# A change to a kernel

A Trainium2 kernel in raw Bass. Each change is traced through the code before it is run; then its result is given, and at the end why.

## The inputs

From the reference program:

~~~python
kernel_name = 'mk_gnn_ffn_d1_gnn_r64_172ed7'
~~~

The reference program's inputs, by name, type and shape:

~~~text
x: float32 [128, 768]
src: int32 [4096]
dst: int32 [4096]
L0_gnn_W1: float32 [768, 6144]
L0_gnn_a_src1: float32 [8, 768]
L0_gnn_a_dst1: float32 [8, 768]
L0_gnn_b1: float32 [6144]
L0_gnn_W2: float32 [6144, 768]
L0_gnn_a_src2: float32 [1, 768]
L0_gnn_a_dst2: float32 [1, 768]
L0_gnn_b2: float32 [768]
L0_ffn_Wg: float32 [768, 8]
L0_ffn_bg: float32 [8]
L0_ffn_W1: float32 [8, 768, 3072]
L0_ffn_b1: float32 [8, 3072]
L0_ffn_W2: float32 [8, 3072, 768]
L0_ffn_b2: float32 [8, 768]
L0_ffn_Wv: float32 [768]
L0_ffn_bv: float32 []
L0_ffn_Wm: float32 [768]
L0_ffn_bm: float32 []
L0_ffn_Wo: float32 [2, 768]
L0_ffn_bo: float32 [768]
L0_ffn_bk_scale: float32 []
~~~

## The kernel

This version passes the check below. Parts that the changes do not touch are left out, as marked.

~~~python
import concourse.bass as bass
from concourse import mybir
from contextlib import ExitStack
P = 128
N = 128
D = 768
HEADS = 8
EDGES = 4096
EXPERTS = 8
HID = 3072
KT = D // P
HB = D // 2
QU = HID // D
CAP = 64
# ... lines 15 to 19 left out
EPS = 1e-5
# ... lines 21 to 34 left out
WIDE = HID // 2
BANK = 512
CHUNKS = KT
DOWN = 2 * QU
# ... lines 39 to 45 stand in the diff
    ALU, ACT = mybir.AluOpType, mybir.ActivationFunctionType
    AX = mybir.AxisListType.X
    V, S, G, T = nc.vector, nc.scalar, nc.gpsimd, nc.tensor
    ctx = ExitStack()
    with ctx:
        ctx.enter_context(nc.allow_non_contiguous_dma(reason="the gate's columns, 768 words each"))
        def sem(name):
            return ctx.enter_context(nc.semaphore(name))
# ... lines 54 to 61 left out
        def place(name, shape, dt=f32):
            t = nc.alloc_sbuf_tensor_at(name, shape, dt, offset=top[0])
            top[0] += size(shape, dt)
            return t
        def region(tenants):
            first, end, got = top[0], top[0], []
            for tensors in tenants:
                top[0] = first
                got += [place(*t) for t in tensors]
                end = max(end, top[0])
            top[0] = end
# ... lines 73 to 76 left out
        x_sb = place("x_sb", [P, D])
        src_hot, dst_hot, early_rows, eluT, _ = region([
            [("src_hot", [P, 8, P], bf16), ("dst_hot", [P, 8, P], bf16), ("early_rows", [1, 3, 2, D])],
            [("eluT", [P, (HEADS - 1) * KT, P]), ("gap", [P, D])]])
# ... lines 81 to 89 left out
        chunks = [nc.alloc_sbuf_tensor_at(f"chunk{i}", [P, HID], f32, offset=moe_base + at)
                  for i, at in enumerate(chunk_at)]
        lowers = [nc.alloc_sbuf_tensor_at(f"lower{i}", [P, 3, D], f32, offset=moe_base + at)
                  for i, at in enumerate(lower_at)]
# ... lines 94 to 117 left out
        gb2_rows, stage_rows, extra0 = region([
            [("gb2_rows", [P, 2, D]), ("stage_rows", [1, 2, D])],
            [("extra0", [P, HID])]])
        chunks_on = [extra0, extra1] + chunks[0:4]
        x1 = place("x1", [P, D])
        xc, xT, att2_rows, upper = region([[("xc", [P, D]), ("xT", [P, KT, P])], [("att2_rows", [P, 2, D])],
                                           [("upper", [P, WIDE])]])
        xn, eluT_end = region([[("xn", [P, D])], [("eluT_end", [P, KT, P])]])
        (att_e, att_p, att_T, elu_y, elu_e, spare, h2_sb, wide_i, wide, gathered, biased, hidden, y_sb,
         place_now) = region([
             [("att_e", [P, GROUP, P]), ("att_p", [P, GROUP, P]), ("att_T", [P, GROUP, P]),
              ("elu_y", [P, 2, 3, P]), ("elu_e", [P, 2, 3, P])],
             [("spare", [P, 3, GROUP, P]), ("h2_sb", [P, D])],
             [("wide_i", [P, 2, P], i32), ("wide", [P, 2, P])],
             [("gathered", [P, KT, CAP]), ("biased", [P, 2, 3, 2, CAP]),
              ("hidden", [P, QU, 3, 2, CAP]), ("y_sb", [P, HB]), ("place_now", [P, CAP])]])
# ... lines 134 to 136 left out
        free_f = place("free_f", [P, P])
        part_f = place("part_f", [P, 1])
        ident = place("ident", [P, P])
        ident_b = place("ident_b", [P, P], bf16)
        later = place("later", [P, P])
        slot_no = place("slot_no", [P, 2, CAP])
        wv_half = place("wv_half", [P, HB])
        ones = place("ones", [P, P])
        gb1_T = place("gb1_T", [P, 3, 2 * HEADS])
        b1_T = place("b1_T", [P, EXPERTS + 1, QU * KT])
        b1_over = place("b1_over", [P, EXPERTS, QU * KT])
# ... lines 148 to 161 stand in the diff
        prob = place("prob", [P, EXPERTS])
        hot_tile = place("hot", [P, EXPERTS])
        hot = hot_tile[:, :]
        hot_top = place("hot_top", [P, EXPERTS])
        hot_T = place("hot_T", [EXPERTS, P])
        mask_bias, place_top = region([[("mask_bias", [P, P])], [("place_top", [P, P])]])
        best8 = place("best8", [P, EXPERTS])
        rank = place("rank", [P, EXPERTS + 2])
        over = place("over", [P, EXPERTS])
# ... lines 171 to 187 left out
        to_nodes = place("to_nodes", [CH, P])
        assert top[0] <= nc.sbuf_usable_end, (top[0], nc.sbuf_usable_end)
        ps = ctx.enter_context(nc.psum_tensor("ps", [P, 8, 512], f32))
# ... lines 191 to 196 stand in the diff
        mean_ready, mean_spread = sem("mean_ready"), sem("mean_spread")
        moe_in = [sem(f"moe_in{i}") for i in range(LOADS)]
        lead_in = [sem(f"lead_in{i}") for i in range(LOADS)]
        up_done = sem("up_done")
        used = sem("used")
        x_based = sem("x_based")
# ... lines 203 to 208 left out
        iota_done, pool_ones = sem("iota_done"), sem("pool_ones")
        dve_step = sem("dve_step")
        consts = sem("consts")
# ... lines 212 to 218 stand in the diff
        alpha_used = sem("alpha_used")
        att_scores, att_shift, att_exp = sem("att_scores"), sem("att_shift"), sem("att_exp")
# ... lines 221 to 229 stand in the diff
        score_ready, score_turned, thr_ready, thr_done = (sem("score_ready"), sem("score_turned"),
                                                          sem("thr_ready"), sem("thr_done"))
        upper_ready = sem("upper_ready")
        turned, biased_ready, gelu_done = sem("turned"), sem("biased_ready"), sem("gelu_done")
        y_ready, scattered, bias_added = sem("y_ready"), sem("scattered"), sem("bias_added")
        place_ready, place_turned, place_T_ready = (sem("place_ready"), sem("place_turned"),
                                                    sem("place_T_ready"))
        gather_done, gathered_ready = sem("gather_done"), sem("gathered_ready")
# ... lines 238 to 243 left out
        def elu_part(first, n):
            end = (HEADS - 1) * KT
            return eluT[:, first:first + n, :] if first < end else eluT_end[:, first - end:first - end + n, :]
        def used_after(r):
            return GNN_HALVES + LOADS * r
        def blocks(t):
            return t.rearrange("p (b c) -> p b c", b=2)
        block = ctx.enter_context(nc.Block())
        @block.sync
        def _(sp):
            def gnn_half(n):
                unit, half = n // 2, n % 2
                if unit < HEADS:
                    rows_ = gw1[half * 3 * P:(half + 1) * 3 * P, unit * D:(unit + 1) * D]
                else:
                    at = (unit - HEADS) * D + half * 3 * P
                    rows_ = gw2[at:at + 3 * P, :]
                return rows_.rearrange("(k p) c -> p k c", p=P)
            def load_small():
                for target, view in (
# ... lines 264 to 266 left out
                    (b2_sb[BO_ROW:BO_ROW + 1, :], bo),
                        (gate_w[:, :, 0:EXPERTS], wg.rearrange("(k p) e -> p k e", p=P)),
                        (gate_w[:, :, EXPERTS:EXPERTS + 1], wm.rearrange("(k p) e -> p k e", p=P)),
                        (gate_b[:, 0:EXPERTS], bg.to_broadcast([P, EXPERTS])),
                        (gate_b[:, EXPERTS:EXPERTS + 1], bm.to_broadcast([P, 1])),
                        (bv_c[:, :], bv.to_broadcast([P, 1])),
                        (bk_c[:, :], bks.to_broadcast([P, 1])),
                        (wv_half[0:CAP, :], wv[:, 0:HB].to_broadcast([CAP, HB])),
                        (wv_half[CAP:P, :], wv[:, HB:D].to_broadcast([CAP, HB]))):
                    sp.dma_start(target, view).then_inc(small_in, 16)
            sp.dma_start(x_sb[:, :], x).then_inc(x_in, 16)
# ... lines 278 to 285 left out
            def load_round(r, e, first=0):
                for i in range(first, LOADS):
                    sp.wait_ge(used, used_after(r - 1) + i + 1 - first)
                    load(r, e, i, moe_in, chunks_on, lowers_on)
            for n in range(GNN_HALVES):
# ... lines 291 to 297 left out
                if n == 1:
                    for j, vectors in enumerate((gas1, gad1)):
                        sp.dma_start(early_rows[0:1, :, j, :], vectors[0:EARLY, :].unsqueeze(0)).then_inc(early_in, 16)
# ... lines 301 to 314 left out
                if n == 25:
                    sp.wait_ge(x_based, 1)
# ... lines 317 to 336 left out
            sp.dma_start(out, xc[:, :]).then_inc(out_done, 16)
            sp.wait_ge(out_done, 16)
        @block.gpsimd
        def _(pool):
# ... lines 341 to 354 left out
            pool.wait_ge(var_ready, 1)
            pool.wait_ge(pool_ones, 1)
            G.tensor_tensor(col(RSTD), col(VAR), half_pow[:, :], ALU.pow).then_inc(rstd_ready, 1)
# ... lines 358 to 379 left out
            pool.wait_ge(var_ready, 2)
            G.tensor_tensor(col(RSTD), col(VAR), half_pow[:, :], ALU.pow).then_inc(rstd_ready, 1)
# ... lines 382 to 389 left out
            for at in range(2):
                for row, sign in ((0, 1.0), (1, 1.0), (2, -1.0), (3, -1.0)):
                    first = 4 * row + 2 * at + row % 2
                    G.memset(cf_w[:, at, first::16], sign)
# ... lines 394 to 401 left out
            G.tensor_tensor(wo_rows[:, 1, :], wo_rows[:, 1, :], minus_bk[:, :].to_broadcast([P, D]),
                            ALU.mult).then_inc(rows_scaled, 1)
        @block.scalar
        def _(act):
            act.dma_start(edges_i[:, 0, :], src.rearrange("(p j) -> p j", p=P)).then_inc(edges_in, 16)
            act.dma_start(edges_i[:, 1, :], dst.rearrange("(p j) -> p j", p=P)).then_inc(edges_in, 16)
            S.preload_act_table(ACT.Exp)
            act.wait_ge(x_in, 16)
            S.activation(xc[:, HB:D], x_sb[:, HB:D], ACT.Identity, accum_out=col(HALFSUM)).then_inc(half_summed, 1)
            def take_head(h):
                act.wait_ge(used, 2 * (h + 1))
                b = 2 * (h % 2)
                S.activation(blocks(h_sb[:, h, :]), ps[:, b:b + 2, 0:HB], ACT.Identity,
                             scale=col(RSTD)).then_inc(h_ready, 1)
            def exponents(a, n):
                act.wait_ge(att_shift, a + 1)
                S.activation(att_p[:, 0:n, :], att_e[:, 0:n, :], ACT.Exp).then_inc(att_exp, 1)
            def elu_exponent(k):
                act.wait_ge(elu_in, k + 1)
                S.activation(elu_e[:, k % 2, :, :], elu_e[:, k % 2, :, :], ACT.Exp).then_inc(elu_exp, 1)
# ... lines 422 to 425 left out
            S.copy(gb1_T[:, :, :].rearrange("p k g -> p (k g)"), ps[:, 4, 0:HEADS * KT])
            S.copy(b1_T[:, 0:EXPERTS, :].rearrange("p e (g k) -> p k (e g)", k=3),
# ... lines 428 to 437 left out
            take_head(7)
            exponents(1, GROUP)
            for k in range(8, 16):
# ... lines 441 to 456 stand in the diff
            def round_(r, first=False):
                def take_upper(s):
                    act.wait_ge(up_done, 3 * r + s + 1)
                    S.copy(upper[:, s * BANK:(s + 1) * BANK], ps[:, s, 0:BANK]).then_inc(upper_ready, 1)
                def gelu(q):
                    act.wait_ge(biased_ready, QU * r + q + 1)
                    S.activation(hidden[:, q, :, :, :], biased[:, q % 2, :, :, :],
                                 ACT.Gelu_apprx_tanh).then_inc(gelu_done, 1)
                if not first:
                    take_y(r)
                act.wait_ge(place_turned, r + 1)
                S.copy(place_T[:, :], ps[:, 5, HB:512]).then_inc(place_T_ready, 1)
# ... lines 469 to 472 left out
            def take_y(n):
                act.wait_ge(used, used_after(n))
                S.copy(y_sb[:, :], ps[:, 4, 0:HB]).then_inc(y_ready, 1)
            round_(0, first=True)
# ... lines 477 to 481 left out
            S.activation(wo_rows[:, 0, :], wo_rows[:, 0, :], ACT.Identity, scale=bk_c[:, :]).then_inc(rows_scaled, 1)
# ... lines 483 to 485 left out
        def _(dve):
            steps = [0]
            def step(ins):
                steps[0] += 1
                ins.then_inc(dve_step, 1)
                dve.wait_ge(dve_step, steps[0])
            dve.wait_ge(iota_done, 2)
            V.tensor_copy(free_f[:, :], free_i[:, :])
            V.memset(ones[:, :], 1.0)
            V.memset(rank[:, EXPERTS + 1:EXPERTS + 2], 0.0)
            step(V.tensor_copy(part_f[:, :], part_i[:, :]))
            V.tensor_scalar(later[:, :], free_f[:, :], part_f[:, :], None, ALU.is_gt)
            V.tensor_scalar(ident_b[:, :], free_f[:, :], part_f[:, :], None, ALU.is_equal)
            V.tensor_scalar(e8[:, :], free_f[:, 0:EXPERTS], -float(EXPERTS), None, ALU.add)
            for copy in range(2):
                V.tensor_scalar(slot_no[:, copy, :], free_f[:, 0:CAP], 1.0, None, ALU.add)
            V.tensor_scalar(ident[:, :], free_f[:, :], part_f[:, :], None, ALU.is_equal).then_inc(consts, 1)
            dve.wait_ge(consts, 1)
            def take_mean(i):
                V.tensor_scalar(col(MEAN), col(SUM), col(HALFSUM), 1.0 / D, ALU.add, ALU.mult).then_inc(mean_ready, 1)
                dve.wait_ge(mean_ready, i)
            def normalise(source, i):
                V.tensor_scalar(xc[:, :], source[:, :], col(MEAN), None, ALU.subtract).then_inc(xc_ready, 1)
                dve.wait_ge(xc_ready, i)
                step(V.tensor_tensor_reduce(out=xn[:, :], in0=xc[:, :], in1=xc[:, :], scale=1.0, scalar=0.0,
                                            op0=ALU.mult, op1=ALU.add, accum_out=col(SS)))
                V.tensor_scalar(col(VAR), col(SS), 1.0 / D, EPS, ALU.mult, ALU.add).then_inc(var_ready, 1)
            def take_xT():
                dve.wait_ge(mean_spread, 1)
                step(V.tensor_copy(mean_row[:, :], ps[:, 4, 0:P]))
                for half in range(2):
                    dve.wait_ge(xT_done, half + 1)
                    V.tensor_tensor(xT[:, 3 * half:3 * half + 3, :],
                                    ps[:, 5 + half, 0:HB].rearrange("p (k t) -> p k t", k=3),
                                    mean_row[:, :].unsqueeze(1).to_broadcast([P, 3, P]),
                                    ALU.subtract).then_inc(xT_first, 1)
            dve.wait_ge(x_in, 16)
            step(V.reduce_sum(col(SUM), x_sb[:, 0:HB], AX))
# ... lines 524 to 526 left out
            normalise(x_sb, 1)
            dve.wait_ge(edges_in, 32)
            step(V.tensor_copy(edges_f[:, :, :], edges_i[:, :, :]))
            def hot_edges(c):
                if c:
                    dve.wait_ge(hot_used, c)
                for j, target in ((0, src_hot), (1, dst_hot)):
                    last = V.tensor_tensor(target[:, :, :], free_f[:, :].unsqueeze(1).to_broadcast([P, 8, P]),
# ... lines 535 to 546 stand in the diff
                step(V.tensor_scalar(mask_bias[:, :], ps[:, 7, 0:P], 0.0, NEG, ALU.is_equal, ALU.mult))
            def head_alpha(h):
                dve.wait_ge(h_ready, h + 1)
                dve.wait_ge(spread, h + 1)
                for j in range(2):
                    dot = V.tensor_tensor_reduce(out=xc[:, :], in0=h_sb[:, h, :], in1=att_rows[:, h % 2, j, :],
                                                 scale=1.0, scalar=0.0, op0=ALU.mult, op1=ALU.add,
                                                 accum_out=alpha[:, j, h:h + 1])
# ... lines 555 to 558 left out
            def attention(a, n, dst_alpha, turned_at):
# ... lines 560 to 563 left out
                step(V.tensor_tensor(p, R, dst_alpha.unsqueeze(2).to_broadcast(shape), ALU.add))
                step(V.scalar_tensor_tensor(out=e, in0=p, scalar=0.2, in1=p, op0=ALU.mult, op1=ALU.max))
                step(V.tensor_tensor(e, e, mask_bias[:, :].unsqueeze(1).to_broadcast(shape), ALU.add))
                step(V.reduce_max(col(MX, n), e, AX))
                V.tensor_tensor(e, e, col(MX, n).unsqueeze(2).to_broadcast(shape), ALU.subtract).then_inc(att_shift, 1)
                dve.wait_ge(att_exp, a + 1)
                step(V.tensor_tensor(p, p, counts[:, :].unsqueeze(1).to_broadcast(shape), ALU.mult))
                step(V.reduce_sum(col(SS, n), p, AX))
                step(V.reciprocal(col(RS, n), col(SS, n)))
                V.tensor_tensor(p, p, col(RS, n).unsqueeze(2).to_broadcast(shape), ALU.mult).then_inc(att_prob, 1)
                dve.wait_ge(att_turned, a + 1)
                V.tensor_copy(att_T[:, 0:n, :].rearrange("p h s -> p (h s)"), turned_at).then_inc(att_ready, 1)
            def elu(k):
# ... lines 577 to 581 left out
                step(V.tensor_tensor(y, ps[:, 5 + k % 2, 0:HB].rearrange("p (j t) -> p j t", j=3),
                                     gb1_T[:, :, k].unsqueeze(2).to_broadcast(shape), ALU.add))
# ... lines 584 to 587 left out
            def elu_out(k):
                dve.wait_ge(elu_exp, k + 1)
                V.scalar_tensor_tensor(out=elu_part(3 * k, 3), in0=elu_e[:, k % 2, :, :], scalar=-1.0,
                                       in1=elu_y[:, k % 2, :, :], op0=ALU.add, op1=ALU.add).then_inc(elu_ready, 1)
# ... lines 592 to 601 left out
            step(V.tensor_scalar(shifted[:, 3:4], shifted[:, 0:1], -1.0, float(CH - 1), ALU.mult, ALU.add))
            V.tensor_scalar(to_forward[:, 0:CH], free_f[:, 0:CH], shifted[:, 0:1], None, ALU.is_equal)
            V.tensor_scalar(to_back[:, BACK:CP], free_f[:, 0:CH], shifted[:, 3:4], None, ALU.is_equal)
            V.tensor_scalar(step_mask[:, :], free_f[:, 0:CL], shifted[:, 1:2], None, ALU.is_equal)
            V.tensor_scalar(own_chunk[:, :], free_f[0:CP, 0:CH], shifted[0:CP, 2:3], CHUNK_SCALE,
                            ALU.is_equal, ALU.mult)
            V.tensor_scalar(direction[:, 0:1], part_f[0:CP, :], float(CH), None, ALU.is_lt)
            V.tensor_scalar(direction[:, 1:2], part_f[0:CP, :], float(BACK), None, ALU.is_ge)
            V.tensor_scalar(to_chunks[:, :], wide[0:2, 1, 0:CP], part_f[0:2, :], None, ALU.is_equal)
            V.tensor_scalar(turn_back[:, :], free_f[0:CP, 0:CH], part_f[0:CP, :], None, ALU.add)
            step(V.tensor_scalar(to_nodes[:, :], wide[0:CH, 0, :], part_f[0:CH, :], None, ALU.is_equal))
            V.tensor_scalar(turn_back[:, :], turn_back[:, :], float(CP - 1), None, ALU.is_equal)
# ... lines 614 to 622 left out
            for h in range(4):
# ... lines 624 to 626 left out
                    elu(2 * h + 1)
                if h == 2:
                    elu(6)
# ... lines 630 to 636 stand in the diff
            elu_out(15)
            def dot2(j, b):
                return V.tensor_tensor_reduce(out=elu_e[:, b, :, :].rearrange("p k t -> p (k t)"), in0=ps[:, b, 0:HB],
                                              in1=att2_rows[:, j, b * HB:(b + 1) * HB], scale=1.0, scalar=0.0,
                                              op0=ALU.mult, op1=ALU.add, accum_out=alpha2[:, j, b:b + 1])
            dve.wait_ge(spread, HEADS + 2)
            V.tensor_scalar(att_e[:, 1, :], mask_bias[:, :], -1.0, None, ALU.mult)
            V.tensor_scalar(att2_rows[:, :, :], att2_rows[:, :, :], -1.0, None, ALU.mult).then_inc(rows_turned, 1)
            dve.wait_ge(rows_turned, 1)
# ... lines 646 to 656 left out
            step(V.tensor_scalar(p, ps[:, 4, 0:P], alpha2[:, 1, 0:1], alpha2[:, 1, 1:2], ALU.add, ALU.add))
# ... lines 658 to 660 left out
            V.tensor_tensor_reduce(out=p, in0=p, in1=counts[:, :], scale=1.0, scalar=0.0, op0=ALU.mult,
                                   op1=ALU.add, accum_out=col(SS)).then_inc(att_prob, 1)
            dve.wait_ge(att_prob, 3)
# ... lines 664 to 703 stand in the diff
            step(V.tensor_scalar(route_f[:, 0:1], route_f[:, 0:1], float(ROUNDS), None, ALU.add))
            V.tensor_copy(route[:, :], route_f[:, :]).then_inc(route_ready, 1)
            dve.wait_ge(gate_exp, 1)
            V.reduce_sum(col(SS), prob[:, :], AX)
            step(V.tensor_scalar(col(SCORE), col(SCORE), 1.0, None, ALU.add))
            V.reciprocal(col(SCORE), col(SCORE)).then_inc(score_ready, 1)
            step(V.reciprocal(col(TOPP), col(SS)))
            V.tensor_scalar(hot_top[:, :], hot, col(TOPP), None, ALU.mult)
            V.tensor_scalar(place_top[:, :], slot_no[:, :, :].rearrange("p a j -> p (a j)"), rank[:, 0:1],
                            col(TOPP), ALU.is_equal, ALU.mult).then_inc(top_ready, 1)
            def take_gathered(r_done, bank):
# ... lines 715 to 725 stand in the diff
            step(V.match_replace(out=score_row[:, 1, :], in_to_replace=top16[:, 0:8],
                                 in_values=score_row[:, 0, :], imm_value=-1.0))
            V.max(top16[:, 8:16], score_row[:, 1, :]).then_inc(thr_ready, 1)
            dve.wait_ge(small_in, 16 * SMALL)
            V.tensor_scalar(minus_bk[:, :], bk_c[:, :], -1.0, None, ALU.mult).then_inc(minus_ready, 1)
            step(V.tensor_tensor_reduce(out=best8[:, :], in0=over[:, :], in1=rank[:, 0:EXPERTS], scale=1.0,
                                        scalar=0.0, op0=ALU.mult, op1=ALU.add, accum_out=rank[:, 8:9]))
            step(V.tensor_scalar(rank[:, 8:9], rank[:, 8:9], -float(CAP), None, ALU.add))
# ... lines 734 to 739 stand in the diff
                V.tensor_scalar(own_step[:, :], step_mask[:, :], keep[:, :], None, ALU.mult)
            def round_(r, first=False):
                def add_bias(q):
                    dve.wait_ge(turned, QU * r + q + 1)
                    if not (first and q < 2):
                        dve.wait_ge(gelu_done, QU * r + q - 1)
                    V.tensor_tensor(biased[:, q % 2, :, :, :],
                                    ps[:, q, 0:HB].rearrange("p (k b j) -> p k b j", k=3, b=2),
                                    b1_T[:, bass.ds(r, 1), :]
                                    .rearrange("p o (b q k) -> p q k (o b)", b=2, q=QU)[:, q]
                                    .unsqueeze(3).to_broadcast([P, 3, 2, CAP]),
                                    ALU.add).then_inc(biased_ready, 1)
# ... lines 752 to 762 stand in the diff
                add_bias(3)
            round_(0, first=True)
            dve.wait_ge(route_ready, 1)
# ... lines 766 to 769 left out
            V.tensor_tensor_reduce(out=blocks(xc[:, :]), in0=ps[:, 6:8, 0:HB], in1=blocks(wv_row[:, :]),
                                   scale=1.0, scalar=0.0, op0=ALU.mult, op1=ALU.add,
                                   accum_out=col(VSUM)).then_inc(first_dot, 1)
            dve.wait_ge(first_dot, 1)
            V.tensor_scalar(col(VBASE), col(VSUM), bv_c[:, :], None, ALU.add)
            dve.wait_ge(used, used_after(rounds))
            V.tensor_tensor_reduce(out=xc[:, 0:HB], in0=ps[:, 4, 0:HB], in1=wv_half[:, :], scale=1.0,
                                   scalar=0.0, op0=ALU.mult, op1=ALU.add, accum_out=col(VSLOT)).then_inc(last_dot, 1)
            dve.wait_ge(last_placed, 1)
            V.scalar_tensor_tensor(out=v_steps[:, :], in0=ps[:, 3, 0:1].to_broadcast([P, CL]), scalar=col(VBASE),
                                   in1=step_mask[:, :], op0=ALU.add, op1=ALU.mult).then_inc(v_ready, 1)
# ... lines 781 to 783 left out
            for i in range(CL):
                n = 4 * (CL + 1 - i)
                step(V.tensor_tensor(cf_t[:, 0:n], cf_w[:, i + 1, 4:4 + n], cf_w[:, i, 0:n], ALU.subtract))
                step(V.scalar_tensor_tensor(out=cf_w[:, i + 2, 0:n], in0=cf_w[:, i + 1, 0:n],
                                            scalar=cf_v[:, i:i + 1], in1=cf_t[:, 0:n], op0=ALU.mult, op1=ALU.add))
            V.tensor_tensor(cf_m[:, :, :].rearrange("p c (a b) -> p c a b", a=2),
                            cf_w[:, CL:CL + 2, 0:8].unsqueeze(1).to_broadcast([CP, CH, 2, 8]),
                            own_chunk[:, :].unsqueeze(2).unsqueeze(3).to_broadcast([CP, CH, 2, 8]),
# ... lines 792 to 797 left out
            for c in range(1, GC):
                before = mm[:, :, 0] if c == 1 else cf_pre[:, c - 1]
                for b in range(2):
                    last = V.tensor_tensor(cf_px[:, :, :, b, :], mm[:, :, c],
                                           before[:, :, :, 2 * b].unsqueeze(2).to_broadcast([2, GC, 4, 4]), ALU.mult)
# ... lines 803 to 809 left out
            for g in range(GC - 1):
                step(V.tensor_tensor(cf_x[:, :, :], cf_pre[:, GC - 1, g],
                                     starts[:, g, 0].unsqueeze(1).to_broadcast([2, 4, 4]), ALU.mult))
                step(V.reduce_sum(starts[:, g + 1, 0], cf_x[:, :, :], AX))
            for c in range(GC - 1):
                last = V.tensor_tensor(cf_sx[:, :, c], mm[:, :, 0] if c == 0 else cf_pre[:, c],
                                       starts[:, :, 0].unsqueeze(2).to_broadcast([2, GC, 4, 4]), ALU.mult)
# ... lines 817 to 821 left out
            V.tensor_tensor(cf_s[:, :, :], cf_s[:, :, :], cf_n[:, :].unsqueeze(2).to_broadcast([2, CH, 4]),
                            ALU.mult).then_inc(cf_ready, 1)
            dve.wait_ge(cf_moved, 2)
            step(V.tensor_tensor(cf_p[:, :, :], ps[0:CP, 5, 0:4 * CH].rearrange("p (c m) -> p c m", c=CH),
                                 own_chunk[:, :].unsqueeze(2).to_broadcast([CP, CH, 4]), ALU.mult))
            step(V.reduce_sum(cf_b[:, :], cf_p[:, :, :].rearrange("p c m -> p m c"), AX))
            step(V.tensor_tensor(cf_y[:, :, :, :], cf_w[:, 1:CL + 2, 0:8].rearrange("p s (a b) -> p s a b", a=2),
                                 cf_b[:, :].unsqueeze(1).unsqueeze(1).to_broadcast([CP, CL + 1, 2, 4]), ALU.mult))
# ... lines 830 to 836 left out
            step(V.tensor_tensor(cf_a[:, :, 1], cf_q[:, 2, :, 0], cf_q[:, 2, :, 1], ALU.subtract))
# ... lines 838 to 858 left out
            V.scalar_tensor_tensor(out=xc[:, :], in0=wo_rows[:, 1, :], scalar=feats[:, 1:2], in1=xc[:, :],
                                   op0=ALU.mult, op1=ALU.add).then_inc(final_ready, 1)
        @block.tensor
        def _(pe):
# ... lines 863 to 921 left out
            def head_down(h, halves=(0, 1)):
                for half in halves:
                    pe.wait_ge(elu_ready, 2 * h + half + 1)
# ... lines 925 to 933 left out
            def last_head_down(h):
                for b in range(2):
                    for half in range(2):
                        n = 2 * (HEADS + h) + half
                        if b == 0:
                            pe.wait_ge(elu_ready, 2 * h + half + 1)
# ... lines 940 to 949 left out
            def turn_biases():
                pe.wait_ge(small_in, 16 * SMALL)
                for k in range(3):
                    T.transpose(ps[:, 4, 16 * k:16 * (k + 1)], gb1_rows[:, k * P:(k + 1) * P], ident[0:16, 0:16])
                for k in range(3):
                    last = T.transpose(ps[:, 4, 192 + 64 * k:256 + 64 * k], b1_rows[:, k:HB:3], ident[0:64, 0:64])
# ... lines 956 to 1015 left out
            pe.wait_ge(rows_turned, 1)
            T.matmul(ps[:, 4, 0:P], ident[:, :], att_e[:, 1, :], start=True, stop=False)
            pe.wait_ge(dots2_half, 1)
            T.matmul(ps[:, 4, 0:P], alpha2[:, 0, 0:1].to_broadcast([P, P]), ident[:, :], start=False, stop=False)
            stay_warm(WARM[2])
# ... lines 1021 to 1035 stand in the diff
            stay_warm(WARM[5], 0)
            for half in range(2):
# ... lines 1038 to 1044 stand in the diff
                    pe.wait_ge(xT_second, 1)
                last = T.matmul(ps[:, 7, 0:EXPERTS + 1], xT[:, k, :], gate_w[:, k, :], start=(k == 0),
# ... lines 1047 to 1071 stand in the diff
                    T.matmul(ps[:, 6 + b, 0:HB], hot_T[:, :], b2_sb[0:EXPERTS, b * HB:(b + 1) * HB],
                             start=True, stop=True)
            def round_(r, first=False):
                upper_homes, lower_homes = (chunks, lowers) if first else (chunks_on, lowers_on)
                def landed(i):
                    if first:
# ... lines 1078 to 1080 left out
                def up(k):
                    landed(k)
                    for s in range(3):
                        for b in range(2):
                            at = b * WIDE + s * BANK
                            last = T.matmul(ps[b * CAP:(b + 1) * CAP, s, 0:BANK], gathered[:, k, :],
                                            upper_homes[k][:, at:at + BANK], start=(k == 0), stop=(k == KT - 1))
                        if k == KT - 1 and s < 2:
                            last.then_inc(up_done, 1)
                    if k == KT - 1:
                        last.then_inc(up_done, 1)
                    else:
                        last.then_inc(used, 1)
                def turn_upper(q):
                    pe.wait_ge(upper_ready, 3 * r + min(q + 1, 3))
                    for k in range(3):
                        last = T.transpose(ps[:, q, k * P:(k + 1) * P], upper[:, q * HB + k:(q + 1) * HB:3],
                                           ident[:, :])
# ... lines 1099 to 1101 left out
                def down(q):
                    pe.wait_ge(gelu_done, QU * r + q + 1)
                    for b in range(2):
                        i = 2 * q + b
                        landed(CHUNKS + i)
                        for k in range(3):
                            for c in range(2):
                                last = T.matmul(ps[c * CAP:(c + 1) * CAP, 4, 0:HB], hidden[:, q, k, b, :],
                                                lower_homes[i][:, k, c * HB:(c + 1) * HB],
# ... lines 1111 to 1137 stand in the diff
                pe.wait_ge(place_T_ready, r + 1)
                gather(5)
                down(0)
                turn_upper(2)
                down(1)
                turn_upper(3)
                if first:
                    T.matmul(ps[:, 3, HB:HB + 1], ones[0:1, :], top16[0:1, KEEP - 1:KEEP], start=True,
# ... lines 1146 to 1148 left out
            def scatter(n):
                pe.wait_ge(y_ready, n)
                for b in range(2):
                    last = T.matmul(ps[:, 6 + b, 0:HB], place_T[b * CAP:(b + 1) * CAP, :],
                                    y_sb[b * CAP:(b + 1) * CAP, :], start=False, stop=True,
                                    skip_group_check=True)
                last.then_inc(scattered, 1)
            round_(0, first=True)
# ... lines 1157 to 1160 left out
            pe.wait_ge(last_dot, 1)
            T.matmul(ps[:, 3, 0:1], place_T[:, :], col(VSLOT), start=True, stop=True).then_inc(last_placed, 1)
            pe.wait_ge(v_ready, 1)
# ... lines 1164 to 1171 stand in the diff
            pe.wait_ge(cf_ready, 1)
            T.matmul(ps[0:2, 5, 0:16 * CH], direction[:, :], cf_m[:, :, :].rearrange("p c m -> p (c m)"),
                     start=True, stop=True).then_inc(cf_moved, 1)
            for b in range(2):
                last = T.matmul(ps[:, 6 + b, 0:HB], bk_c[BO_ROW:BO_ROW + 1, 0:1].to_broadcast([1, P]),
# ... lines 1177 to 1179 left out
            stay_warm(WARM[11], 0)
# ... lines 1181 to 1184 left out
            T.matmul(ps[0:CH, 5, 0:2 * CL], ident[0:CP, 0:CH], cf_a[:, :, :].rearrange("p j c -> p (j c)"),
# ... lines 1186 to 1215 left out
~~~

## The check

Each version is built for the chip and then run in the instruction-level simulator with its race detector on. The run must end, and the outputs must be finite and agree with the reference within bounds. A version can fail by a data race, a semaphore race, a deadlock, NaN or inf, wrong values, a read of memory that it has not written, or a refusal by the build. The simulator fills memory that was never written with NaN and refuses most reads of bytes that still belong to an earlier tile. The race detector takes semaphore waits and drains, with what follows from them, as order. Queue order serves between TensorE's matmuls and transposes, except in the row-tile case below; on another engine it does not order a compute instruction's write after an earlier compute instruction's read, whatever the distance. It also counts as data races, when nothing orders them, two engines on one PSUM bank and 32-partition quadrant, reads included; two matmuls from different row tiles of one tiling mode into one bank and quadrant; and two Pool instructions in which different Q7 cores both read or both write the same 16 partitions, the cores being counted from each operand's start partition. A wait on an engine's compute instruction covers its earlier compute instructions. Most reads of SBUF or PSUM bytes last written under another tensor's name are refused, padding included.

## Change 1, to the kernel above

~~~diff
--- before.py
+++ after.py
@@ -39,7 +39,7 @@
 LOADS = CHUNKS + DOWN
 EARLY = 3
 ATONCE = 6
-WARM = (3, 5, 2, 2, 2, 2, 2, 5, 2, 0, 8, 12)
+WARM = (3, 5, 2, 2, 2, 0, 1, 3, 2, 0, 8, 12)
 def gnn_moe_kernel(nc, x, src, dst, gw1, gas1, gad1, gb1, gw2, gas2, gad2, gb2,
                    wg, bg, w1, b1, w2, b2, wv, bv, wm, bm, wo, bo, bks, out):
     f32, f32r, bf16, i32 = mybir.dt.float32, mybir.dt.float32r, mybir.dt.bfloat16, mybir.dt.int32
@@ -148,14 +148,12 @@
         b2_sb = place("b2_sb", [BO_ROW + 1, D])
         gate_w = place("gate_w", [P, KT, EXPERTS + 1])
         gate_b = place("gate_b", [P, EXPERTS + 1])
-        gate_mean = place("gate_mean", [P, EXPERTS + 1])
         bv_c = place("bv_c", [P, 1])
         bk_c = place("bk_c", [P, 1])
         minus_bk = place("minus_bk", [P, 1])
         half_pow = place("half_pow", [P, 1])
         alpha = place("alpha", [P, 2, HEADS])
         alpha2 = place("alpha2", [P, 2, 2])
-        sums2 = place("sums2", [P, 2])
         small = place("small", [P, 64])
         e8 = place("e8", [P, EXPERTS])
         logit = place("logit", [P, EXPERTS + 1])
@@ -191,6 +189,7 @@
         def col(i, n=1):
             return small[:, i:i + n]
         SUM, MEAN, VAR, RSTD, MX, SS, RS = 0, 1, 2, 3, 4, 12, 20
+        HSUM, BASE, SHARE, SQUARES, FIRST = 36, 37, 38, 39, 41
         TOPP, VSUM, VSLOT, SCORE, VBASE, SMAX, IDX, HALFSUM = 28, 29, 30, 31, 32, 33, 34, 35
         gnn_in = [sem(f"gnn_in{i}") for i in range(RING)]
         first_in = [sem(f"first_in{k}") for k in range(3)]
@@ -212,7 +211,7 @@
         var_ready, rstd_ready = sem("var_ready"), sem("rstd_ready")
         xc_ready, xT_done = sem("xc_ready"), sem("xT_done")
         xT_first, xT_second = sem("xT_first"), sem("xT_second")
-        xn_ready, pre_split = sem("xn_ready"), sem("pre_split")
+        full_ready = sem("full_ready")
         hot_ready, hot_used = sem("hot_ready"), sem("hot_used")
         bias_done, bias_ready = sem("bias_done"), sem("bias_ready")
         h_ready = sem("h_ready")
@@ -221,9 +220,10 @@
         att_prob, att_turned, att_ready = sem("att_prob"), sem("att_turned"), sem("att_ready")
         agg_done, elu_in, elu_exp, elu_ready = sem("agg_done"), sem("elu_in"), sem("elu_exp"), sem("elu_ready")
         h2_ready, out2_done = sem("h2_ready"), sem("out2_done")
-        rows_turned, gather_half, gathered_half = sem("rows_turned"), sem("gather_half"), sem("gathered_half")
+        rows_turned, first_gather, first_gathered = sem("rows_turned"), sem("first_gather"), sem("first_gathered")
         h2_half, dots2_half, dots2_done, x1_half = sem("h2_half"), sem("dots2_half"), sem("dots2_done"), sem("x1_half")
-        mean2_ready, squares, gate_centred, gate_sums = sem("mean2_ready"), sem("squares"), sem("gate_centred"), sem("gate_sums")
+        mean2_ready, squares, base_ready = sem("mean2_ready"), sem("squares"), sem("base_ready")
+        base_half, out2_sum, first_hot, first_rank = sem("base_half"), sem("out2_sum"), sem("first_hot"), sem("first_rank")
         logit_done, gate_in, gate_exp = sem("logit_done"), sem("gate_in"), sem("gate_exp")
         onehot_ready, rank_done, hot_T_ready = sem("onehot_ready"), sem("rank_done"), sem("hot_T_ready")
         route_ready, score_exp = sem("route_ready"), sem("score_exp")
@@ -441,16 +441,26 @@
                 elu_exponent(k)
             act.wait_ge(used, GNN_HALVES)
             act.wait_ge(dots2_done, 2)
-            S.copy(blocks(h2_sb[:, :]), ps[:, 0:2, 0:HB]).then_inc(h2_ready, 1)
+            S.activation(blocks(h2_sb[:, :]), ps[:, 0:2, 0:HB], ACT.Identity, accum_out=col(HSUM)).then_inc(h2_ready, 1)
             act.wait_ge(att_shift, 3)
             S.activation(att_p[:, 0, :], att_e[:, 0, :], ACT.Exp, bias=col(MX), scale=-1.0).then_inc(att_exp, 1)
+            act.wait_ge(mean2_ready, 1)
+            S.activation(x1[:, HB:D], x1[:, HB:D], ACT.Identity, bias=col(MEAN)).then_inc(base_half, 1)
+            act.wait_ge(x1_half, 1)
+            S.activation(xc[:, 0:HB], x1[:, 0:HB], ACT.Square, scale=D ** -0.5, accum_out=col(SQUARES)).then_inc(squares, 1)
             act.wait_ge(xT_done, 3)
             S.copy(xT[:, 0:3, :].rearrange("p k t -> p (k t)"), ps[:, 5, 0:HB]).then_inc(xT_first, 1)
-            act.wait_ge(mean2_ready, 1)
-            S.activation(xc[:, :], x1[:, :], ACT.Square, bias=col(MEAN), accum_out=col(SS)).then_inc(squares, 1)
+            act.wait_ge(x1_half, 2)
+            S.activation(xc[:, HB:D], x1[:, HB:D], ACT.Square, scale=D ** -0.5, accum_out=col(SQUARES + 1)).then_inc(squares, 1)
+            for i, (first, end, bank) in enumerate(((0, 1, 5), (1, 3, 3))):
+                act.wait_ge(first_gather, i + 1)
+                S.copy(gathered[:, first:end, :].rearrange("p k j -> p (k j)"),
+                       ps[:, bank, 0:(end - first) * CAP]).then_inc(first_gathered, 1)
             act.wait_ge(gate_in, 1)
             S.activation(prob[:, :], prob[:, :], ACT.Exp)
             S.activation(col(SCORE), logit[:, EXPERTS:EXPERTS + 1], ACT.Exp, scale=-1.0).then_inc(gate_exp, 1)
+            act.wait_ge(first_gather, 3)
+            S.copy(gathered[:, 3:KT, :].rearrange("p k j -> p (k j)"), ps[:, 5, 0:3 * CAP]).then_inc(first_gathered, 1)
             S.preload_act_table(ACT.Gelu_apprx_tanh)
             act.wait_ge(hot_turned, 1)
             S.copy(hot_T[:, :], ps[0:EXPERTS, 7, 0:P]).then_inc(hot_T_ready, 1)
@@ -535,12 +545,6 @@
                                            edges_f[:, j, 8 * c:8 * c + 8].unsqueeze(2).to_broadcast([P, 8, P]),
                                            ALU.is_equal)
                 last.then_inc(hot_ready, 1)
-            def centre_gate():
-                dve.wait_ge(gate_sums, 1)
-                step(V.tensor_scalar(gate_mean[:, :], ps[:, 6, 0:EXPERTS + 1], 1.0 / D, None, ALU.mult))
-                V.tensor_tensor(gate_w[:, :, :], gate_w[:, :, :],
-                                gate_mean[:, :].unsqueeze(1).to_broadcast([P, KT, EXPERTS + 1]),
-                                ALU.subtract).then_inc(gate_centred, 1)
             def take_counts():
                 dve.wait_ge(hot_used, 4)
                 V.tensor_copy(counts[:, :], ps[:, 7, 0:P])
@@ -630,7 +634,10 @@
                     elu(7)
                     elu_out(7)
             dve.wait_ge(spread, HEADS + 1)
-            V.tensor_tensor(x1[:, :], x_sb[:, :], gb2_rows[:, 0, :], ALU.add).then_inc(x_based, 1)
+            V.scalar_tensor_tensor(out=x1[:, :], in0=x_sb[:, :], scalar=1.0, in1=gb2_rows[:, 0, :], op0=ALU.mult,
+                                   op1=ALU.add, accum_out=col(SUM)).then_inc(x_based, 1)
+            dve.wait_ge(x_based, 1)
+            V.tensor_scalar(col(BASE), col(SUM), -1.0 / D, None, ALU.mult).then_inc(base_ready, 1)
             attention(1, GROUP, alpha[:, 1, GROUP:2 * GROUP], ps[:, 4, 0:512])
             for k in range(8, 16):
                 elu(k)
@@ -664,40 +671,46 @@
             V.reciprocal(col(RS), col(SS))
             dve.wait_ge(att_turned, 3)
             V.tensor_copy(att_T[:, 0, :], ps[:, 4, P:2 * P]).then_inc(att_ready, 1)
-            centre_gate()
             dve.wait_ge(att_ready, 3)
+            step(V.tensor_scalar(col(SHARE), col(RS), -1.0 / D, None, ALU.mult))
+            dve.wait_ge(out2_sum, 1)
+            dve.wait_ge(base_ready, 1)
+            V.tensor_scalar(col(MEAN), ps[:, 7, 0:1], col(SHARE), col(BASE), ALU.mult,
+                            ALU.add).then_inc(mean2_ready, 1)
+            dve.wait_ge(mean2_ready, 1)
+            step(V.tensor_scalar(x1[:, 0:HB], x1[:, 0:HB], col(MEAN), None, ALU.add))
             for b in range(2):
                 dve.wait_ge(out2_done, b + 1)
+                if b:
+                    dve.wait_ge(base_half, 1)
                 V.scalar_tensor_tensor(out=x1[:, b * HB:(b + 1) * HB], in0=ps[:, 2 + b, 0:HB], scalar=col(RS),
-                                       in1=x1[:, b * HB:(b + 1) * HB], op0=ALU.mult, op1=ALU.add,
-                                       accum_out=sums2[:, b:b + 1]).then_inc(x1_half, 1)
-            dve.wait_ge(x1_half, 2)
-            step(V.tensor_scalar(col(SUM), sums2[:, 0:1], sums2[:, 1:2], None, ALU.add))
-            V.tensor_scalar(col(MEAN), col(SUM), -1.0 / D, None, ALU.mult).then_inc(mean2_ready, 1)
+                                       in1=x1[:, b * HB:(b + 1) * HB], op0=ALU.mult,
+                                       op1=ALU.add).then_inc(x1_half, 1)
             dve.wait_ge(xT_done, 4)
             V.tensor_copy(xT[:, 3:KT, :].rearrange("p k t -> p (k t)"), ps[:, 6, 0:HB]).then_inc(xT_second, 1)
-            dve.wait_ge(mean2_ready, 1)
-            dve.wait_ge(squares, 1)
-            V.tensor_scalar(col(VAR), col(SS), 1.0 / D, EPS, ALU.mult, ALU.add).then_inc(var_ready, 1)
+            dve.wait_ge(squares, 2)
+            V.tensor_scalar(col(VAR), col(SQUARES), col(SQUARES + 1), EPS, ALU.add, ALU.add).then_inc(var_ready, 1)
             dve.wait_ge(logit_done, 1)
             dve.wait_ge(rstd_ready, 2)
             step(V.scalar_tensor_tensor(out=logit[:, :], in0=ps[:, 7, 0:EXPERTS + 1], scalar=col(RSTD),
                                         in1=gate_b[:, :], op0=ALU.mult, op1=ALU.add))
             step(V.reduce_max(col(SMAX), logit[:, 0:EXPERTS], AX))
+            V.tensor_scalar(col(FIRST), logit[:, 0:1], col(SMAX), None, ALU.is_equal).then_inc(first_hot, 1)
+            V.tensor_scalar(prob[:, :], logit[:, 0:EXPERTS], col(SMAX), None, ALU.subtract).then_inc(gate_in, 1)
+            dve.wait_ge(first_hot, 1)
+            step(V.tensor_tensor(col(FIRST), col(FIRST), col(RSTD), ALU.mult))
+            dve.wait_ge(first_rank, 1)
+            V.tensor_scalar(place_now[:, :], free_f[:, 0:CAP], ps[:, 6, 0:1], col(FIRST), ALU.is_equal,
+                            ALU.mult).then_inc(place_ready, 1)
             step(V.scalar_tensor_tensor(out=best8[:, :], in0=logit[:, 0:EXPERTS], scalar=col(SMAX), in1=e8[:, :],
                                         op0=ALU.is_equal, op1=ALU.mult))
             step(V.tensor_reduce(col(IDX), best8[:, :], AX, ALU.min))
             V.tensor_scalar(hot, e8[:, :], col(IDX), None, ALU.is_equal).then_inc(onehot_ready, 1)
-            V.tensor_scalar(prob[:, :], logit[:, 0:EXPERTS], col(SMAX), None, ALU.subtract).then_inc(gate_in, 1)
-            V.tensor_scalar(xn[:, :], x1[:, :], col(MEAN), col(RSTD), ALU.add, ALU.mult).then_inc(xn_ready, 1)
             dve.wait_ge(rank_done, 1)
             step(V.scalar_tensor_tensor(out=rank[:, 0:EXPERTS], in0=ps[:, 7, 16:24], scalar=1.0, in1=hot,
                                         op0=ALU.add, op1=ALU.mult))
-            V.tensor_scalar(place_now[:, :], slot_no[:, 0, :], rank[:, 0:1], None,
-                            ALU.is_equal).then_inc(place_ready, 1)
             dve.wait_ge(rank_done, 2)
-            step(V.tensor_scalar(over[:, :], ps[:, 6, 0:EXPERTS], float(CAP), None, ALU.is_gt))
-            dve.wait_ge(place_ready, 1)
+            step(V.tensor_scalar(over[:, :], ps[:, 6, 16:24], float(CAP), None, ALU.is_gt))
             V.reduce_sum(route_f[:, 0:1], over[:, :], AX)
             step(V.tensor_tensor_reduce(out=best8[:, :], in0=over[:, :], in1=free_f[:, 0:EXPERTS], scale=1.0,
                                         scalar=0.0, op0=ALU.mult, op1=ALU.add, accum_out=route_f[:, 1:2]))
@@ -715,11 +728,6 @@
                 dve.wait_ge(gather_done, r_done)
                 view = ps[:, bank, 0:HB].rearrange("p (k j) -> p k j", k=KT)
                 V.tensor_copy(gathered[:, :, :], view).then_inc(gathered_ready, 1)
-            for half in range(2):
-                dve.wait_ge(gather_done if half else gather_half, 1)
-                V.tensor_copy(gathered[:, 3 * half:3 * half + 3, :],
-                              ps[:, 3 if half else 5, 0:3 * CAP].rearrange("p (k j) -> p k j", k=3)
-                              ).then_inc(gathered_ready if half else gathered_half, 1)
             dve.wait_ge(score_turned, 1)
             step(V.tensor_copy(score_row[:, 0, :], ps[0:1, 4, 0:P]))
             step(V.max(top16[:, 0:8], score_row[:, 0, :]))
@@ -734,6 +742,8 @@
             step(V.tensor_tensor(b1_over[:, :, :], b1_T[:, 0:EXPERTS, :],
                                  over[:, :].unsqueeze(2).to_broadcast([P, EXPERTS, QU * KT]), ALU.mult))
             step(V.reduce_sum(b1_T[:, EXPERTS, :], b1_over[:, :, :].rearrange("p e j -> p j e"), AX))
+            dve.wait_ge(mean2_ready, 1)
+            V.tensor_scalar(xn[:, :], x1[:, :], col(MEAN), None, ALU.subtract).then_inc(full_ready, 1)
             def take_threshold():
                 dve.wait_ge(thr_done, 1)
                 step(V.tensor_scalar(keep[:, :], col(SCORE), ps[:, 3, HB:HB + 1], None, ALU.is_ge))
@@ -752,11 +762,11 @@
                 dve.wait_ge(place_turned, r + 1)
                 V.tensor_scalar(place_top[:, :], slot_no[:, :, :].rearrange("p a j -> p (a j)"),
                                 rank[:, bass.ds(r + 1, 1)], col(TOPP), ALU.is_equal, ALU.mult)
-                V.tensor_scalar(place_now[:, :], slot_no[:, 0, :], rank[:, bass.ds(r + 1, 1)], None,
-                                ALU.is_equal).then_inc(place_ready, 1)
+                V.tensor_scalar(place_now[:, :], slot_no[:, 0, :], rank[:, bass.ds(r + 1, 1)], col(RSTD),
+                                ALU.is_equal, ALU.mult).then_inc(place_ready, 1)
                 add_bias(0)
                 add_bias(1)
-                take_gathered(r + 2, 5)
+                take_gathered(r + 1, 5)
                 add_bias(2)
                 if first:
                     take_threshold()
@@ -1021,15 +1031,12 @@
             pe.wait_ge(alpha_used, HEADS + 1)
             T.matmul(ps[:, 4, 0:P], alpha2[:, 0, 1:2].to_broadcast([P, P]), ident[:, :], start=False,
                      stop=True).then_inc(att_scores, 1)
-            for k in range(KT):
-                last = T.matmul(ps[:, 6, 0:EXPERTS + 1], ones[:, :], gate_w[:, k, :], start=(k == 0),
-                                stop=(k == KT - 1))
-            last.then_inc(gate_sums, 1)
             stay_warm(WARM[3])
             turn_weights(2, 1, P)
             stay_warm(WARM[4])
             pe.wait_ge(att_ready, 3)
             pe.wait_ge(h2_ready, 1)
+            T.matmul(ps[:, 7, 0:1], att_T[:, 0, :], col(HSUM), start=True, stop=True).then_inc(out2_sum, 1)
             for b in range(2):
                 T.matmul(ps[:, 2 + b, 0:HB], att_T[:, 0, :], h2_sb[:, b * HB:(b + 1) * HB],
                          start=True, stop=True).then_inc(out2_done, 1)
@@ -1038,7 +1045,7 @@
                 pe.wait_ge(x1_half, half + 1)
                 turn_x_half(x1, half)
             stay_warm(WARM[6], 0)
-            pe.wait_ge(gate_centred, 1)
+            pe.wait_ge(mean2_ready, 1)
             pe.wait_ge(xT_first, 3)
             for k in range(KT):
                 if k == 3:
@@ -1047,25 +1054,22 @@
                                 stop=(k == KT - 1))
             last.then_inc(logit_done, 1)
             stay_warm(WARM[7], 0)
-            pe.wait_ge(onehot_ready, 1)
-            T.matmul(ps[:, 7, 16:24], later[:, :], hot, start=True, stop=True).then_inc(rank_done, 1)
-            T.matmul(ps[:, 6, 0:EXPERTS], ones[:, :], hot, start=True, stop=True).then_inc(rank_done, 1)
+            pe.wait_ge(first_hot, 1)
+            T.matmul(ps[:, 6, 0:1], later[:, :], col(FIRST), start=True, stop=True).then_inc(first_rank, 1)
             stay_warm(WARM[8], 0)
             def gather(bank):
                 for k in range(KT):
-                    last = T.matmul(ps[:, bank, k * CAP:(k + 1) * CAP], xn[:, k * P:(k + 1) * P],
+                    last = T.matmul(ps[:, bank, k * CAP:(k + 1) * CAP], x1[:, k * P:(k + 1) * P],
                                     place_now[:, :], start=True, stop=True)
                 last.then_inc(gather_done, 1)
-            pe.wait_ge(xn_ready, 1)
+            def gather_first(first, end, bank):
+                for k in range(first, end):
+                    last = T.matmul(ps[:, bank, (k - first) * CAP:(k - first + 1) * CAP], x1[:, k * P:(k + 1) * P],
+                                    place_now[:, :], start=True, stop=True)
+                last.then_inc(first_gather, 1)
             pe.wait_ge(place_ready, 1)
-            for half in range(2):
-                for k in range(3):
-                    c = (3 * half + k) * P
-                    last = T.matmul(ps[:, 3 if half else 5, k * CAP:(k + 1) * CAP], xn[:, c:c + P],
-                                    place_now[:, :], start=True, stop=True)
-                last.then_inc(gather_done if half else gather_half, 1)
-            pe.wait_ge(score_ready, 1)
-            T.matmul(ps[0:1, 4, 0:P], col(SCORE), ident[:, :], start=True, stop=True).then_inc(score_turned, 1)
+            gather_first(0, 1, 5)
+            gather_first(1, 3, 3)
             def first_ffn():
                 pe.wait_ge(hot_T_ready, 1)
                 for b in range(2):
@@ -1111,27 +1115,36 @@
                                                 start=(i == 0 and k == 0), stop=(i == DOWN - 1 and k == 2))
                         last.then_inc(used, 1)
                 if first:
-                    pe.wait_ge(gathered_half, 1)
-                else:
-                    pe.wait_ge(gathered_ready, r + 1)
-                up(0)
-                if first:
+                    pe.wait_ge(first_gathered, 1)
+                    up(0)
+                    pe.wait_ge(onehot_ready, 1)
+                    T.matmul(ps[:, 7, 16:24], later[:, :], hot, start=True, stop=True).then_inc(rank_done, 1)
+                    T.matmul(ps[:, 6, 16:24], ones[:, :], hot, start=True, stop=True).then_inc(rank_done, 1)
+                    gather_first(3, KT, 5)
+                    pe.wait_ge(first_gathered, 2)
+                    up(1)
+                    pe.wait_ge(score_ready, 1)
+                    T.matmul(ps[0:1, 4, 0:P], col(SCORE), ident[:, :], start=True, stop=True).then_inc(score_turned, 1)
                     pe.wait_ge(top_ready, 1)
                     T.matmul(ps[0:EXPERTS, 7, 0:P], hot_top[:, :], ident[:, :], start=True,
                              stop=True).then_inc(hot_turned, 1)
+                    up(2)
+                    first_ffn()
+                    pe.wait_ge(first_gathered, 3)
+                    up(3)
+                    pe.wait_ge(thr_ready, 1)
+                    T.transpose(ps[:, 5, HB:512], place_top[:, :], ident[:, :]).then_inc(place_turned, 1)
+                    up(4)
+                    up(5)
                 else:
+                    pe.wait_ge(gathered_ready, r)
+                    up(0)
                     scatter(r)
-                up(1)
-                if first:
-                    first_ffn()
-                up(2)
-                if first:
-                    pe.wait_ge(thr_ready, 1)
-                T.transpose(ps[:, 5, HB:512], place_top[:, :], ident[:, :]).then_inc(place_turned, 1)
-                if first:
-                    pe.wait_ge(gathered_ready, 1)
-                for k in range(3, KT):
-                    up(k)
+                    up(1)
+                    up(2)
+                    T.transpose(ps[:, 5, HB:512], place_top[:, :], ident[:, :]).then_inc(place_turned, 1)
+                    for k in range(3, KT):
+                        up(k)
                 turn_upper(0)
                 turn_upper(1)
                 pe.wait_ge(place_ready, r + 2)
@@ -1164,8 +1177,9 @@
             T.matmul(ps[0:CP, 2, 0:CL], to_forward[:, :], v_steps[:, :], start=True, stop=False)
             T.matmul(ps[0:CP, 2, 0:CL], to_back[:, :], v_steps[:, ::-1], start=False, stop=True).then_inc(v_turned, 1)
             pe.wait_ge(first_dot, 1)
+            pe.wait_ge(full_ready, 1)
             for b in range(2):
-                T.matmul(ps[:, 6 + b, 0:HB], ident[:, :], x1[:, b * HB:(b + 1) * HB], start=False, stop=True,
+                T.matmul(ps[:, 6 + b, 0:HB], ident[:, :], xn[:, b * HB:(b + 1) * HB], start=False, stop=True,
                          skip_group_check=True)
             scatter(rounds)
             stay_warm(WARM[10], 0)
~~~

### Trace

1. Hunks in order.
 - WARM: counts 5, 6 and 7 shrink.
 - `gate_mean` and `sums2` are removed; columns HSUM 36, BASE 37, SHARE 38, SQUARES 39 and 40, FIRST 41 of `small` [P, 64] are added.
 - Semaphores are renamed or added: `full_ready`, `first_gather`, `first_gathered`, `base_ready`, `base_half`, `out2_sum`, `first_hot`, `first_rank`.
 - ScalarE: an accumulated `h2_sb` copy, a shift of the upper half of `x1`, two half squares, three copies into `gathered` from banks 5, 3, 5.
 - VectorE: `centre_gate` goes; `x1` base with a sum; MEAN from bank 7 column 0; `x1` centred in place; FIRST and `place_now` from bank 6 column 0; `over` from bank 6 columns 16 to 23; the first gather copies go; a late `xn`; later `place_now` scaled by RSTD; `take_gathered(r + 1, 5)`.
 - TensorE: gate sums go; the `out2_sum` matmul, the `first_rank` matmul, `gather_first`, a new order inside the first round, final residual from `xn`.

2. Mean path. ScalarE writes `col(HSUM)` as the accumulator of the instruction that increments `h2_ready`; TensorE does `pe.wait_ge(h2_ready, 1)` before `T.matmul(ps[:, 7, 0:1], att_T[:, 0, :], col(HSUM), ...)`. VectorE waits `out2_sum`, then reads bank 7. MEAN becomes sum·(-RS/D) + BASE, with BASE = -SUM/D. This equals minus the mean of the new `x1`. `col(SHARE)` is a step and `base_ready` is waited. `col(RS)` is covered because the later `att_ready` wait 3 covers earlier VectorE instructions. The next printed bank 7 write, the logits, waits `mean2_ready`. This path closes.

3. Centring `x1`. VectorE shifts columns 0 to 383, and ScalarE shifts 384 to 767 after `mean2_ready` 1. For b = 1 VectorE does `dve.wait_ge(base_half, 1)` before its in-place update. For b = 0 its own `step` covers the shift. TensorE's `turn_x_half` waits `x1_half` 1, then 2. ScalarE's squares wait the same values. With scale D^-0.5 the two accumulators sum to the variance, and VectorE waits `squares` 2. This closes.

4. Logits without gate centring: since `x1` is centred, x1·gate_w needs no correction. `pe.wait_ge(mean2_ready, 1)` and `xT_first` 3 precede; `xT_second` guards k = 3. RSTD is then applied by `logit`. The values agree.

5. Is FIRST safely shared? VectorE writes it with `V.tensor_scalar(col(FIRST), logit[:, 0:1], col(SMAX), None, ALU.is_equal).then_inc(first_hot, 1)`. TensorE does `pe.wait_ge(first_hot, 1)` and then reads it as the moving operand in `T.matmul(ps[:, 6, 0:1], later[:, :], col(FIRST), start=True, stop=True).then_inc(first_rank, 1)`. So the read follows the first write.

6. VectorE goes on: the `prob` subtraction, `dve.wait_ge(first_hot, 1)`, then `step(V.tensor_tensor(col(FIRST), col(FIRST), col(RSTD), ALU.mult))`. That writes `small[:, 41:42]`, the same bytes TensorE reads. `first_hot` is VectorE's own increment, so it proves only that the first write landed. Could another wait order TensorE's read before this write? The one that would, `dve.wait_ge(first_rank, 1)`, stands after the multiply. Between `first_hot` and the multiply no VectorE wait depends on TensorE, and TensorE has none on the multiply before its matmul. The engines are independent and synchronise only through semaphores, as the Trainium skill's architecture overview states. The read on TensorE and the overwrite on VectorE are therefore unordered.

7. If the overwrite came first, the rank would be a sum of RSTD values rather than a count, and `free_f == rank` would miss. The intended value needs the unscaled one-hot. The race is present on any schedule, since no edge exists either way.

8. Bank traffic in the first round. Bank 5: `gather_first(0, 1, 5)` follows `xT_first` 3, ScalarE's read of that bank. Bank 3: its VectorE reader ended at `x1_half` 2. The second use of bank 5 comes after `first_gathered` 1. Bank 6: the 16:24 write follows `place_ready`, after VectorE's read of column 0. Bank 7: the rank matmul follows `onehot_ready`, after the logits read. The transpose into bank 5 follows `first_gathered` 3. All close.

9. Deadlock. ScalarE's chain is `first_gather` 1 and 2, `gate_in`, then `first_gather` 3. TensorE reaches gather 3 after `onehot_ready`, which VectorE produces without waiting on ScalarE's exponent. `score_ready` needs `gate_exp`, which stands before ScalarE's wait for gather 3. `rank_done` follows `up(0)`, which needs only `first_gathered` 1 and the landed weights. No cycle is seen in the printed lines.

10. Counts. The first gather no longer increments `gather_done` or `gathered_ready`, so `take_gathered(r + 1, 5)` waits 1 at r = 0 and the next round waits `gathered_ready, r` = 1. These agree. Later `place_now` carries RSTD and multiplies centred `x1`, which matches the former `xn`. The late `xn` is `x1` minus MEAN, that is, the uncentred residual, and `full_ready` is waited before the final matmuls. This closes.

11. Only the FIRST overwrite remains. It is unordered on every schedule, and no earlier fault was found in the printed lines. The forecast is a data race on `small[:, 41:42]` between TensorE's `first_rank` matmul and VectorE's in-place multiply by RSTD.

Verdict before the run: it fails with a data race (chance of passing: 4 in 100).

### Result

The version failed with a data race.

~~~text
RaceCondition: Single-core race (core 0)
READ(small_162) without proper synchronization with prior op WRITE(small_162) which is DVE instruction #197, but this READ is only synchronized with DVE instructions through #195.
Prior Instruction I-1158 : DVE TensorTensor wait:S[first_hot]>=1 out=[dt.float32@small_162_set+41:[[64, 128], [1, 1]]] in=[dt.float32@small_162_set+41:[[64, 128], [1, 1]], dt.float32@small_162_set+3:[[64, 128], [1, 1]]] op=AluOpType.mult  update:S[dve_step]++1
Current Instruction I-1903 :  PE Matmult wait:S[first_hot]>=1 out=[dt.float32@ps_set+3072:[[4096, 128], [1, 1]]] in=[dt.float32@small_162_set+41:[[64, 128], [1, 1]], dt.float32@later_146_set:[[128, 128], [1, 128]]] start_tensor_calc=True stop_tensor_calc=True tile_size=(128, 128) tile_position=(0, 0)  update:S[first_rank]++1
~~~

## Trying a fix

Step 6 found it: I-1158 is the DVE multiply over `small` column 41, I-1903 the PE matmul reading it, both behind `first_hot` only. The repair can put that read before the multiply; `first_rank` already signals it, so the existing wait only has to stand one line earlier.

~~~diff
--- before.py
+++ after.py
@@ -699,6 +699,6 @@
             V.tensor_scalar(prob[:, :], logit[:, 0:EXPERTS], col(SMAX), None, ALU.subtract).then_inc(gate_in, 1)
             dve.wait_ge(first_hot, 1)
+            dve.wait_ge(first_rank, 1)
             step(V.tensor_tensor(col(FIRST), col(FIRST), col(RSTD), ALU.mult))
-            dve.wait_ge(first_rank, 1)
             V.tensor_scalar(place_now[:, :], free_f[:, 0:CAP], ps[:, 6, 0:1], col(FIRST), ALU.is_equal,
                             ALU.mult).then_inc(place_ready, 1)
~~~

The `first_rank` matmul needs only `first_hot`, which VectorE has already raised, so the earlier wait closes no cycle. It orders the read of the unscaled one-hot before the multiply, and still precedes the read of bank 6. No count or space changes. The remaining risk is a second fault hidden behind this one, in the reordered first round or its left-out lines; the printed bank and buffer orders appear closed. Chance of passing: 87 in 100.

The patched version passed the check.

The run confirms that the earlier wait removes the reported race and that no other fault stops the check; the patched version was not run on a chip. The patch cures the fault with a wait the program already had. It gives up the overlap of VectorE's multiply with TensorE's matmul. Writing the product to a column of its own, and reading it there for `place_now`, would keep that overlap.

## Why change 1 failed

The deciding rule is the Trainium skill's architecture overview: engines run in parallel, and order comes only from semaphores between them. Before the change, the rank matmul read `hot`, which the printed lines do not rewrite after `onehot_ready`, and RSTD was applied in `xn`; no operand of that matmul was scaled in place while it could still be read.

A chip would be exposed too: if the multiply lands first, the rank sums RSTD values instead of counting tokens, and slots can come out wrong. How often that happens was not measured.

The trace in hindsight. The forecast was right. Step 6 decided it, and it holds.

Step 8 rested partly on left-out lines: the body of `turn_x_half`, hence its banks, is not printed. Step 9's deadlock check was limited to printed lines. The patched version, which differs only in where the wait on `first_rank` stands, passed, and so settles the doubts of steps 8 and 9 for the simulator, in that version. No second fault was named.

To carry over. When a change hands a value to another engine and then updates it in place, check that the update is ordered after the reader's completion, by a wait on it or through other waits, and not merely after the producer's own first write.
